# A change to a kernel

A Trainium2 kernel in Tile for eight cores. Each change is traced through the code before it is run; then its result is given, and at the end why.

## The inputs

From the reference program:

~~~python
kernel_name = 'mk_macaron_d1_jaxref_r4_9d2037'
~~~

The reference program's inputs, by name, type and shape, before any split over the cores:

~~~text
L0_attn_resid: bfloat16 [4, 1024, 256]
L0_attn_norm_w: bfloat16 [256]
L0_attn_skip_w: bfloat16 [512, 256]
L0_attn_in_w: bfloat16 [512, 256]
L0_attn_conv_w: bfloat16 [512, 4]
L0_attn_conv_b: bfloat16 [512]
L0_attn_wd1: bfloat16 [64, 512]
L0_attn_wd2: bfloat16 [512, 64]
L0_attn_wd2_b: bfloat16 [512]
L0_attn_wB: bfloat16 [16, 512]
L0_attn_wC: bfloat16 [16, 512]
L0_attn_A_log: bfloat16 [512, 16]
L0_attn_W_D: bfloat16 [512]
L0_attn_out_w: bfloat16 [256, 512]
L0_ffn_cn_w1: bfloat16 [256, 256]
L0_ffn_cn_b1: bfloat16 [256]
L0_ffn_cn_w2: bfloat16 [256, 128]
L0_ffn_cn_b2: bfloat16 [128]
L0_ffn_cn_w3: bfloat16 [128, 64]
L0_ffn_cn_b3: bfloat16 [64]
L0_ffn_cn_w4: bfloat16 [64, 1]
L0_ffn_cn_b4: bfloat16 [1]
L0_ffn_gc_w1: bfloat16 [256, 128]
L0_ffn_gc_b1: bfloat16 [128]
L0_ffn_gc_w2: bfloat16 [128, 64]
L0_ffn_gc_b2: bfloat16 [64]
L0_ffn_gc_w3: bfloat16 [64, 1]
L0_ffn_gc_b3: bfloat16 [1]
L0_ffn_adaptive_range: bfloat16 [1]
~~~

## The kernel

This version passes the check below. Lines that stand in the diff are not repeated here, as marked.

~~~python
import concourse.tile as tile
from concourse import bass, mybir
from concourse.libnrt import ArmIdentity, get_dma_mask_from_physical
from concourse.masks import make_identity
BF = mybir.dt.bfloat16
F32 = mybir.dt.float32
OP = mybir.AluOpType
AF = mybir.ActivationFunctionType
E = mybir.EngineType
GROUP = [list(range(8))]
# ... lines 11 to 18 stand in the diff
    nc = tc.nc
    V, S, G, T, Q = nc.vector, nc.scalar, nc.gpsimd, nc.tensor, nc.sync
    I = lambda k: ins["L0_" + k]
    with (
        tc.sbuf_pool(name="const", bufs=1) as cp,
        tc.sbuf_pool(name="work", bufs=2) as wp,
        tc.psum_pool(name="psum", bufs=1) as pp,
        tc.manual_schedule(engines={E.PE, E.Activation, E.DVE, E.Pool}),
    ):
        def C(shape, dtype, name):
            return cp.tile(shape, dtype, name=name)
        def PS(name, dtype=F32, shape=(128, 512)):
            return pp.tile(list(shape), dtype, name=name, tag="ps", bufs=4)
# ... lines 32 to 53 stand in the diff
        Q.dma_start(out=colb[:, 2:3], in_=I("ffn_gc_b1")[:].unsqueeze(1))
        Q.dma_start(out=colb[0:64, 3:4], in_=I("ffn_gc_b2")[:].unsqueeze(1))
        Q.dma_start(out=colb[:, 4:5], in_=I("ffn_adaptive_range")[:].unsqueeze(0).to_broadcast([128, 1]))
        w3 = load("w3", [128, 64], I("ffn_cn_w3")[:, :])
        w4c = C([65, 2], BF, "w4c")
        Q.dma_start(out=w4c[0:64, 0:1], in_=I("ffn_cn_w4")[:, :])
        Q.dma_start(out=w4c[64:65, 0:1], in_=I("ffn_cn_b4")[:].unsqueeze(0))
        Q.dma_start(out=w4c[0:64, 1:2], in_=I("ffn_gc_w3")[:, :])
        Q.dma_start(out=w4c[64:65, 1:2], in_=I("ffn_gc_b3")[:].unsqueeze(0))
# ... lines 63 to 71 stand in the diff
        Q.dma_start(out=cola[:, 26:30], in_=I("attn_W_D")[:].rearrange("(k p) -> p k", p=128))
        wdc = C([80, 512], BF, "wdc")
        Q.dma_start(out=wdc[0:64, :], in_=I("attn_wd1")[:, :])
        Q.dma_start(out=wdc[64:80, :], in_=I("attn_wC")[:, :])
# ... lines 76 to 82 stand in the diff
        sgn = C([128, 1], F32, "sgn")
        V.memset(sgn[0:64, :], 1.0)
        V.memset(sgn[64:128, :], -1.0)
        epst = C([128, 3], F32, "epst")
        V.memset(epst[:, 0:1], EPS)
        V.memset(epst[:, 1:2], EPS * EPS / (1 + EPS))
# ... lines 89 to 96 stand in the diff
        cmh = C([128, 2, 256], BF, "cmh")
        cmn = C([128, 2, 256], BF, "cmn")
        h3 = [C([65, 256], BF, f"h3{f}") for f in range(2)]
        g2 = C([65, 1], BF, "g2")
        for z in (*h3, g2):
            G.memset(z[64:65, :], 1.0)
# ... lines 103 to 108 stand in the diff
        pz = PS("pz")
        for _ in range(WARM):
            T.matmul(pz[:], zt[:, 0:128], zt[:], start=True, stop=True)
        st = C([128, 4, 6], F32, "st")
        mv = C([128, 4, 2], F32, "mv")
        rs1 = C([128, 4], F32, "rs1")
        xh = C([128, 4, 256], BF, "xh")
        t1 = C([128, 2, 512], BF, "t1")
        xT2 = C([128, 2, 512], BF, "xT2")
        msum1 = C([128, 2], F32, "msum1")
        pm = PS("pm", shape=(128, 2))
        def transp(src, hf):
            tp = PS("tp", BF, (128, 2, 256))
            for k in range(2):
                for q in range(2):
# ... lines 124 to 138 stand in the diff
            for tt in range(4):
                T.matmul(pm[:, k : k + 1], xh[:, tt, k * 128 : (k + 1) * 128], colm[:], start=tt == 0, stop=tt == 3)
        V.tensor_copy(msum1[:], pm[:])
# ... lines 142 to 149 stand in the diff
        gw3r = C([65, 128], BF, "gw3r")
        V.tensor_copy(gw3r[:], w4c[:, 1:2].to_broadcast([65, 128]))
        arf = C([128, 4], F32, "arf")
        V.tensor_scalar(arf[:, 0:1], colf[:, 4:5], sgn[:], None, OP.mult)
# ... lines 154 to 161 stand in the diff
            V.tensor_tensor(cmh[:, j, j * 128 : (j + 1) * 128], cmh[:, j, j * 128 : (j + 1) * 128], idp[:, 0, :], OP.add)
        V.tensor_scalar(cmn[:], cmh[:], -1.0, None, OP.mult)
        def gate(msum, i):
            gm = C([128, 2], BF, f"gm{i}")
            g1 = C([128, 1], BF, f"g1{i}")
            thg = C([128, 1], F32, f"thg{i}")
            off = C([128, 1], F32, f"off{i}")
            def s0():
                mg = C([128, 8, 2], F32, f"mg{i}")
                with tc.collective(replica_groups=GROUP, shared_outs=[mg[:]], sems=1) as cc:
                    inc = cc.remote_dma_broadcast_einops(mg[:], msum[:], remote_sem=cc.sems[0], repeat="R p f -> S p R f")
                    cc.wait_inc(cc.sems[0], inc, acquire=[mg[:]])
                mv4 = mg[:].rearrange("p (a b) f -> p a b f", b=2)
                V.tensor_tensor(gm[:].unsqueeze(1), mv4[:, bass.ds(pair, 1), 0, :], mv4[:, bass.ds(pair, 1), 1, :], OP.add)
            def s1():
                q1 = PS("q1", shape=(128, 1))
                for k in range(2):
                    T.matmul(q1[:], gw1[:, k, :], gm[:, k : k + 1], start=k == 0, stop=k == 1)
                S.activation(g1[:], q1[:], AF.Gelu, bias=gb1c)
            def s2():
                q2 = PS("q2", shape=(64, 1))
                T.matmul(q2[:], gw2[:], g1[:], start=True, stop=True)
                S.activation(g2[0:64, :], q2[:], AF.Gelu, bias=gb2c)
            def s3():
                q3 = PS("q3", shape=(128, 1))
                T.matmul(q3[:], gw3r[:], g2[:], start=True, stop=True)
                S.activation(thg[:], q3[:], AF.Tanh, scale=0.5)
                V.tensor_scalar(off[:], thg[:], arf[:, 2:3], arf[:, 3:4], OP.mult, OP.add)
# ... lines 190 to 216 stand in the diff
                for f in range(2):
                    p2 = PS("p2", shape=(128, 256))
                    for k in range(2):
                        T.matmul(p2[:], w2[:, k, :], h1[f][:, k, :], start=k == 0, stop=k == 1)
                    h2[f] = wp.tile([128, 256], BF, name="h2")
                    S.activation(h2[f][:], p2[:], AF.Gelu, bias=b2c)
                fill(c, 1)
                if c == 0:
                    steps[1]()
                for f in range(2):
                    p3 = PS("p3", shape=(64, 256))
                    T.matmul(p3[:], w3[:], h2[f][:], start=True, stop=True)
                    S.activation(h3[f][0:64, :], p3[:], AF.Gelu, bias=b3c)
                fill(c, 2)
                if c == 0:
                    steps[2]()
                for f in range(2):
                    p4 = PS("p4", shape=(128, 256))
                    T.matmul(p4[:], w4r[:], h3[f][:], start=True, stop=True)
                    th[f] = wp.tile([128, 256], BF, name="th")
# ... lines 237 to 257 stand in the diff
            sq = wp.tile([128, 2, 256], BF, name="sq")
            S.activation(sq[:], d, AF.Square)
            pv = PS("pv", shape=(128, 256))
            for k in range(2):
                T.matmul(pv[:], onesk[:], sq[:, k, :], start=k == 0, stop=k == 1)
            return pv
        def rpow(pv, e, scale=1.0):
            r = wp.tile([128, 256], F32, name="rst", bufs=4)
            S.activation(r[:], pv[:], AF.Abs_reciprocal_sqrt, bias=epst[:, e : e + 1], scale=scale)
            return r
        def bc(ap):
            return ap.unsqueeze(1).to_broadcast([128, 2, 256])
# ... lines 270 to 276 stand in the diff
        wbcT = C([128, 4, 32], BF, "wbcT")
        wdcT = C([128, 4, 80], BF, "wdcT")
# ... lines 279 to 297 stand in the diff
                cola[:, 26:30].unsqueeze(2).to_broadcast([128, 4, 128]),
                OP.mult,
            )
        def prep_wk(i):
            et, kd = i // 2, i % 2
            p = PS("pwk", shape=(128, 4, 128))
            T.matmul(p[:], inw[:, et, kd * 128 : (kd + 1) * 128], cdiag[:, et, :, :], start=True, stop=True)
            V.tensor_scalar(wk[:, kd, :, et * 128 : (et + 1) * 128], p[:], nw[:, kd : kd + 1], None, OP.mult)
        def prep_small():
            p = PS("pwdc", BF, (128, 4, 96))
            for et in range(4):
                T.transpose(p[:, et, 0:80], wdc[:, et * 128 : (et + 1) * 128], ident[0:80, 0:80])
                T.transpose(p[:, et, 80:96], wbr[:, et * 128 : (et + 1) * 128], ident[0:16, 0:16])
            V.tensor_copy(wdcT[:], p[:, :, 0:80])
            V.tensor_copy(wbcT[:, :, 0:16], p[:, :, 80:96])
            V.tensor_copy(wbcT[:, :, 16:32], p[:, :, 64:80])
            p = PS("pwd2", BF, (64, 512))
            for et in range(4):
                T.transpose(p[:, et * 128 : (et + 1) * 128], wd2[:, et, :], ident[:])
            V.tensor_copy(wd2T[:], p[:])
        def prep_skip():
            for kd in range(2):
                p = PS("psk", BF, (128, 4, 128))
                for et in range(4):
                    T.transpose(p[:, et, :], skw[:, et, kd * 128 : (kd + 1) * 128], ident[:])
                V.tensor_scalar(skT[:, kd, :], p[:].rearrange("p a b -> p (a b)"), nw[:, kd : kd + 1], None, OP.mult)
        def prep_out(part):
            if part < 2:
                p = PS("powc", shape=(128, 2, 256))
                for q in range(2):
                    et = part * 2 + q
                    for k in range(2):
                        T.matmul(p[:, q, :], ow[:, k, et * 128 : (et + 1) * 128], cmh[:, k, :], start=k == 0, stop=k == 1)
                S.mul(owc[:, part * 2 : part * 2 + 2, :], p[:], 2.0)
            else:
                k = part - 2
                p = PS("pow", BF, (128, 4, 128))
                for et in range(4):
                    T.transpose(p[:, et, :], ow[:, k, et * 128 : (et + 1) * 128], ident[:])
                S.copy(owT[:, :, k * 128 : (k + 1) * 128], p[:])
        base = C([128, 2, 512], F32, "base")
        pre = C([128, 2, 512], BF, "pre")
        xn = C([128, 2, 516], BF, "xn")
        xa = C([128, 2, 512], BF, "xa")
        halo = C([128, 2, 3], BF, "halo")
# ... lines 343 to 384 stand in the diff
        V.tensor_copy(halo[:], xn[:, :, 513:516])
        with tc.collective(replica_groups=GROUP, shared_outs=[hg[:, 1:9, :]], sems=1) as cc:
            inc = cc.remote_dma_broadcast_einops(hg[:, 1:9, :], halo[:].rearrange("p a b -> p (a b)"), remote_sem=cc.sems[0], repeat="R p f -> S p R f")
# ... lines 388 to 417 stand in the diff
            x_ = C([128, 512], BF, f"xs{et}")
            S.activation(x_[:], pcs[et][:], AF.Silu, bias=cbc[:, et : et + 1])
            xs.append(x_)
        def skip(et):
            pk = PS("pk")
            for kd in range(2):
                T.matmul(pk[:], skT[:, kd, et * 128 : (et + 1) * 128], xn[:, kd, 4:516], start=kd == 0, stop=kd == 1)
            z_ = C([128, 512], BF, f"zs{et}")
            S.activation(z_[:], pk[:], AF.Silu)
            zs.append(z_)
        skip(0)
        prc = PS("prc", shape=(80, 512))
        for et in range(4):
            T.matmul(prc[:], wdcT[:, et, :], xs[et][:], start=et == 0, stop=et == 3)
        rC = C([80, 512], BF, "rC")
        V.tensor_copy(rC[:], prc[:])
        pbt = PS("pbt", shape=(128, 4, 32))
        for tt in range(4):
            for et in range(4):
                T.matmul(pbt[:, tt, :], xs[et][:, tt * 128 : (tt + 1) * 128], wbcT[:, et, :], start=et == 0, stop=et == 3)
        bt2 = C([128, 4, 32, 2], BF, "bt2")
        V.tensor_copy(bt2[:], pbt[:].unsqueeze(3).to_broadcast([128, 4, 32, 2]))
        for et in range(1, 4):
            skip(et)
        delta, uT = [], []
        S.preload_act_table_set("softplus")
        for et in range(4):
            es = slice(et * 128, (et + 1) * 128)
            pd = PS("pd") if et % 2 else PY("pd")
            T.matmul(pd[:], wd2T[:, es], rC[0:64, :], start=True, stop=True)
            dl = C([128, 512], F32, f"delta{et}")
# ... lines 449 to 456 stand in the diff
            G.memset(t_[:], 0.0)
            rcg.append(t_)
        def mkdiag(i, name):
            b_ = C([128, 4, 128], BF, name)
            V.tensor_tensor(
                b_[:].rearrange("p a (b c) -> p a b c", c=2),
                ident[:].rearrange("p (b c) -> p b c", c=2).unsqueeze(1).to_broadcast([128, 4, 64, 2]),
                bt2[:, :, i, :].unsqueeze(2).to_broadcast([128, 4, 64, 2]),
                OP.mult,
            )
            return b_
        bd, cd = {}, {}
        def diags(lo, hi):
            for n in range(lo, hi):
# ... lines 471 to 477 stand in the diff
            pu = PS("pu", BF, (128, 4, 128))
            for tt in range(4):
                T.transpose(pu[:, tt, :], u[:, tt * 128 : (tt + 1) * 128], ident[:])
            ut = C([128, 4, 128], BF, f"uT{et}")
# ... lines 482 to 490 stand in the diff
        with tc.collective(replica_groups=GROUP, shared_outs=[r[:] for r in rcg], sems=len(rcg), stream="carry") as cc:
            def wait_group(g):
                cc.wait_inc(cc.sems[g], MASK_BITS, acquire=[rcg[g][:]])
            for arm in tc.SwitchCoreId([E.Pool], n=128):
                if arm.logical % 2 == 1:
                    cc.wait_entry_barrier(synchronizes=[])
                    wait_group(0)
            def expo(i):
                et, n = divmod(i, 16)
                aa[i] = wp.tile([128, 512], F32, name="a", bufs=5)
                S.activation(aa[i][:], delta[et][:], AF.Exp, scale=nA[:, et, n : n + 1])
            def outer(i):
                et, n = divmod(i, 16)
                pbs[i] = PS("pb")
                for tt in range(4):
                    T.matmul(pbs[i][:, tt * 128 : (tt + 1) * 128], uT[et][:, tt, :], bd[n][:, tt, :], start=True, stop=True)
            def mkcrep(n):
                if n not in ACTN:
                    pcr = PS("pcr")
                    T.matmul(pcr[:], sel[64:80, n, :], rC[64:80, :], start=True, stop=True)
                    S.copy(crep[:, n, :], pcr[:])
            def send(g):
                ck = wp.tile([128, NG], F32, name="ck", bufs=4)
                S.copy(ck[:], hh[g][:, :, 511])
                for arm in tc.SwitchCoreId([E.Pool], n=128):
                    if arm.logical % 2 == 0:
                        peer = ArmIdentity(int(arm) ^ 1, n=128)
                        m = get_dma_mask_from_physical(int(arm), int(peer))
                        cc.remote_dma(
# ... lines 520 to 527 stand in the diff
                if n in ACTN:
                    pht = PS("pht", BF, (128, 4, 128))
                    for tt in range(4):
                        T.transpose(pht[:, tt, :], h[:, tt * 128 : (tt + 1) * 128], ident[:])
                    hts[i] = wp.tile([128, 4, 128], BF, name="ht", bufs=3)
                    S.copy(hts[i][:], pht[:])
                else:
                    gqs[i] = wp.tile([128, 512], BF, name="gq", bufs=4)
                    G.tensor_tensor(gqs[i][:], h, crep[:, n, :], OP.mult)
            def cmul2(i):
                et, n = divmod(i, 16)
                if n in ACTN:
                    for tt in range(4):
                        T.matmul(py[et][:, tt * 128 : (tt + 1) * 128], hts[i][:, tt, :], cd[n][:, tt, :], start=False, stop=n == 15 and tt == 3)
                else:
                    T.matmul(py[et][:], ident[:], gqs[i][:], start=False, stop=n == 15)
            def close(et):
# ... lines 545 to 552 stand in the diff
                outer(i)
                mkcrep(i)
            for i in range(67):
                et, n = divmod(i, 16)
                if i < 64:
                    if n == 0:
                        py[et] = PY("py")
                        T.matmul(py[et][:], wDdiag[:, et, :], xs[et][:], start=True, stop=False)
                    if i % NG == 0:
                        hh[i // NG] = wp.tile([128, NG, 512], BF, name="hq", bufs=5)
                    if i + LA < 64:
                        expo(i + LA)
                    if i + LB < 64:
                        outer(i + LB)
                        if i + LB < 16:
                            mkcrep(i + LB)
# ... lines 569 to 576 stand in the diff
                    if n in ACTN:
# ... lines 578 to 600 stand in the diff
        msum3 = C([128, 2], F32, "msum3")
        V.tensor_tensor(msum3[:], ms4[:, 0, :], ms4[:, 1, :], OP.add)
        V.tensor_scalar(msum3[:], msum3[:], 1.0 / 1024, None, OP.mult)
        out = outs[0][:, :, :].flatten_outer_dims().rearrange("(r h p t) d -> h p r (t d)", h=2, t=2, p=128)
        px = {}
        def toks(ap, q):
# ... lines 607 to 632 stand in the diff
                cc.wait_inc(cc.sems[0], inc, acquire=[ev[:]])
            for h2 in range(2):
                Q.dma_start(out=out[f, :, h2 * 4 : (h2 + 1) * 4], in_=ev[:, h2 * 4 : (h2 + 1) * 4, :])
        steps, off = gate(msum3, 1)
        ffn(t3, steps, off, last2, post2, fill2)
~~~

## The check

Each version is built for the chip and then run in the instruction-level simulator with its race detector on. The run must end, and the outputs must be finite and agree with the reference within bounds. A version can fail by a data race, a semaphore race, a deadlock, NaN or inf, wrong values, a read of memory that it has not written, or a refusal by the build. The simulator fills memory that was never written with NaN and refuses most reads of bytes that still belong to an earlier tile. Tile gives a tile its slot at its first write; tiles of one tag take their slots in the order in which the code first writes them, while other ready work may be reordered; a deadlock over slots is found when the kernel is built. The race detector takes semaphore waits and drains, with what follows from them, as order. Queue order serves between TensorE's matmuls and transposes, except in the row-tile case below; on another engine it does not order a compute instruction's write after an earlier compute instruction's read, whatever the distance. It also counts as data races, when nothing orders them, two engines on one PSUM bank and 32-partition quadrant, reads included; two matmuls from different row tiles of one tiling mode into one bank and quadrant; and two Pool instructions in which different Q7 cores both read or both write the same 16 partitions, the cores being counted from each operand's start partition. A wait on an engine's compute instruction covers its earlier compute instructions. Most reads of SBUF or PSUM bytes last written under another tensor's name are refused, padding included.

## Change 1, to the kernel above

~~~diff
--- before.py
+++ after.py
@@ -11,8 +11,8 @@
 EPS = 1e-5
 MASK_BITS = 1
 NG = 2
-ACTN = (2, 5, 8, 10, 13, 15)
-WARM = 12
+ACTN = (1, 3, 5, 7, 9, 11, 13, 15)
+WARM = 9
 def input_shard_spec():
     return {"L0_attn_resid": (("core_a", "core_b"), "hbm", None)}
 def kernel(tc: tile.TileContext, ins: dict, outs: list) -> None:
@@ -32,22 +32,27 @@
         def PY(name, shape=(128, 512)):
             return pp.tile(list(shape), F32, name=name, tag="py", bufs=2)
         def PO(name, shape):
-            return pp.tile(list(shape), F32, name=name, tag="po", bufs=1)
+            return pp.tile(list(shape), F32, name=name, tag="po", bufs=2)
         xt = C([128, 4, 256], BF, "xt")
         xin = I("attn_resid")[0, :, :].rearrange("(t p) d -> p t d", p=128)
         Q.dma_start(out=xt[:, 0:2, :], in_=xin[:, 0:2, :])
         S.dma_start(out=xt[:, 2:4, :], in_=xin[:, 2:4, :])
-        S.preload_act_table_set("abs_reciprocal_sqrt_and_small")
+        alog = C([128, 4, 16], BF, "alog")
+        S.dma_start(out=alog[:], in_=I("attn_A_log")[:, :].rearrange("(t p) n -> p t n", p=128))
+        S.preload_act_table_set("exp_and_others")
         def load(name, shape, src):
             t = C(shape, BF, name)
             Q.dma_start(out=t[:], in_=src)
             return t
-        colb = C([128, 5], BF, "colb")
+        colb = C([128, 7], BF, "colb")
         V.memset(colb[:], 0.0)
         zt = C([128, 512], BF, "zt")
         V.memset(zt[:], 0.0)
+        cola = C([128, 30], BF, "cola")
+        cwb = cola[:, 0:16].rearrange("p (t k) -> p t k", t=4)
         w1 = load("w1", [128, 2, 256], I("ffn_cn_w1")[:, :].rearrange("(k p) m -> p k m", p=128))
-        b1 = load("b1", [1, 256], I("ffn_cn_b1")[:].unsqueeze(0))
+        Q.dma_start(out=colb[:, 5:7], in_=I("ffn_cn_b1")[:].rearrange("(k p) -> p k", p=128))
+        Q.dma_start(out=cwb, in_=I("attn_conv_w")[:, :].rearrange("(t p) k -> p t k", p=128))
         w2 = load("w2", [128, 2, 128], I("ffn_cn_w2")[:, :].rearrange("(k p) m -> p k m", p=128))
         Q.dma_start(out=colb[:, 0:1], in_=I("ffn_cn_b2")[:].unsqueeze(1))
         Q.dma_start(out=colb[0:64, 1:2], in_=I("ffn_cn_b3")[:].unsqueeze(1))
@@ -63,9 +68,6 @@
         gw1 = load("gw1", [128, 2, 128], I("ffn_gc_w1")[:, :].rearrange("(k p) m -> p k m", p=128))
         gw2 = load("gw2", [128, 64], I("ffn_gc_w2")[:, :])
         inw = load("inw", [128, 4, 256], I("attn_in_w")[:, :].rearrange("(t p) d -> p t d", p=128))
-        cola = C([128, 30], BF, "cola")
-        cwb = cola[:, 0:16].rearrange("p (t k) -> p t k", t=4)
-        Q.dma_start(out=cwb, in_=I("attn_conv_w")[:, :].rearrange("(t p) k -> p t k", p=128))
         Q.dma_start(out=cola[:, 16:18], in_=I("attn_norm_w")[:].rearrange("(k p) -> p k", p=128))
         Q.dma_start(out=cola[:, 18:22], in_=I("attn_conv_b")[:].rearrange("(k p) -> p k", p=128))
         Q.dma_start(out=cola[:, 22:26], in_=I("attn_wd2_b")[:].rearrange("(k p) -> p k", p=128))
@@ -76,7 +78,6 @@
         wbr = load("wbr", [16, 512], I("attn_wB")[:, :])
         wd2 = load("wd2", [128, 4, 64], I("attn_wd2")[:, :].rearrange("(t p) r -> p t r", p=128))
         skw = load("skw", [128, 4, 256], I("attn_skip_w")[:, :].rearrange("(t p) d -> p t d", p=128))
-        alog = load("alog", [128, 4, 16], I("attn_A_log")[:, :].rearrange("(t p) n -> p t n", p=128))
         ow = load("ow", [128, 2, 512], I("attn_out_w")[:, :].rearrange("(k p) e -> p k e", p=128))
         ident = C([128, 128], BF, "ident")
         make_identity(nc, ident[:])
@@ -89,8 +90,6 @@
         V.memset(epst[:, 2:3], EPS / 4)
         colm = C([128, 1], BF, "colm")
         V.memset(colm[:], 1.0 / 1024)
-        onesr = C([1, 256], BF, "onesr")
-        G.memset(onesr[:], 1.0)
         onesk = C([128, 128], BF, "onesk")
         G.memset(onesk[:], 1.0 / 256)
         idp = C([128, 2, 128], BF, "idp")
@@ -103,6 +102,16 @@
         hg = C([128, 9, 6], BF, "hg")
         G.memset(hg[:, 0, :], 0.0)
         G.memset(cmh[:], -0.5 / 256)
+        sel = C([80, 16, 128], BF, "sel")
+        G.tensor_copy(sel[64:80], ident[64:80, 64:80].unsqueeze(2).to_broadcast([16, 16, 128]))
+        cdiag = C([128, 4, 4, 128], BF, "cdiag")
+        for et in range(4):
+            G.tensor_tensor(
+                cdiag[:, et, :, :],
+                ident[:].unsqueeze(1).to_broadcast([128, 4, 128]),
+                cwb[:, et, :].unsqueeze(2).to_broadcast([128, 4, 128]),
+                OP.mult,
+            )
         pid = V.partition_id()
         slot = V.snap((pid % 2) * pid)
         pair = V.snap(pid // 2)
@@ -124,15 +133,23 @@
                     tt = hf * 2 + q
                     T.transpose(tp[:, k, q * 128 : (q + 1) * 128], src[:, tt, k * 128 : (k + 1) * 128], ident[:])
             return tp
+        nA = C([128, 4, 16], F32, "nA")
+        S.activation(nA[:], alog[:], AF.Exp)
+        S.preload_act_table_set("abs_reciprocal_sqrt_and_small")
         tpx = [transp(xt, hf) for hf in range(2)]
+        for tt in range(4):
+            V.bn_stats(st[:, tt, :], xt[:, tt, :])
+            if tt:
+                V.bn_aggr(mv[:, tt - 1, :], st[:, tt - 1, :])
+            if tt == 2:
+                S.activation(rs1[:, 0:2], mv[:, 0:2, 1], AF.Abs_reciprocal_sqrt, bias=epst[:, 0:1])
+        colf = C([128, 7], F32, "colf")
+        V.tensor_copy(colf[:, 4:7], colb[:, 4:7])
+        V.bn_aggr(mv[:, 3, :], st[:, 3, :])
+        S.activation(rs1[:, 2:4], mv[:, 2:4, 1], AF.Abs_reciprocal_sqrt, bias=epst[:, 0:1])
+        for tt in range(4):
+            V.tensor_scalar(xh[:, tt, :], xt[:, tt, :], mv[:, tt, 0:1], rs1[:, tt : tt + 1], OP.subtract, OP.mult)
         for hf in range(2):
-            for tt in (2 * hf, 2 * hf + 1):
-                V.bn_stats(st[:, tt, :], xt[:, tt, :])
-                V.bn_aggr(mv[:, tt, :], st[:, tt, :])
-            S.activation(rs1[:, 2 * hf : 2 * hf + 2], mv[:, 2 * hf : 2 * hf + 2, 1], AF.Abs_reciprocal_sqrt, bias=epst[:, 0:1])
-        for hf in range(2):
-            for tt in (2 * hf, 2 * hf + 1):
-                V.tensor_scalar(xh[:, tt, :], xt[:, tt, :], mv[:, tt, 0:1], rs1[:, tt : tt + 1], OP.subtract, OP.mult)
             tp = transp(xh, hf)
             V.tensor_copy(t1[:, :, hf * 256 : (hf + 1) * 256], tp[:])
         for k in range(2):
@@ -142,8 +159,7 @@
         S.preload_act_table_set("gelu_and_others")
         for hf in range(2):
             S.mul(xT2[:, :, hf * 256 : (hf + 1) * 256], tpx[hf][:], 2.0)
-        colf = C([128, 5], F32, "colf")
-        V.tensor_copy(colf[:], colb[:])
+        V.tensor_copy(colf[:, 0:4], colb[:, 0:4])
         b2c, b3c, gb1c, gb2c = colf[:, 0:1], colf[0:64, 1:2], colf[:, 2:3], colf[0:64, 3:4]
         w4r = C([65, 128], BF, "w4r")
         V.tensor_copy(w4r[:], w4c[:, 0:1].to_broadcast([65, 128]))
@@ -154,8 +170,7 @@
         V.tensor_scalar(arf[:, 1:2], arf[:, 0:1], 0.3, None, OP.mult)
         V.tensor_scalar(arf[:, 2:3], arf[:, 0:1], 0.7, None, OP.mult)
         V.tensor_scalar(arf[:, 3:4], sgn[:], 0.1, None, OP.mult)
-        w1n = C([128, 256], BF, "w1n")
-        V.tensor_scalar(w1n[:], w1[:, 1, :], -1.0, None, OP.mult)
+        G.tensor_scalar(nA[:], nA[:], -1.0, None, OP.mult)
         V.tensor_scalar(idp[:, 0, :], ident[:], 0.5, None, OP.mult)
         V.tensor_scalar(idp[:, 1, :], ident[:], -0.5, None, OP.mult)
         for j in range(2):
@@ -190,27 +205,17 @@
             return [s0, s1, s2, s3], off
         H = [slice(0, 256), slice(256, 512)]
         def ffn(t, steps, off, last, post, fill):
-            p1 = [None, None]
             mm = [None, None]
-            def open1(f, done):
-                p1[f] = PY("p1", (128, 2, 256))
-                for m in range(2):
-                    ms = slice(m * 128, (m + 1) * 128)
-                    T.matmul(p1[f][:, m, :], b1[:, ms], onesr[:], start=m == 0, stop=False)
-                    for k in range(2):
-                        T.matmul(p1[f][:, m, :], w1[:, k, ms], t[:, k, H[f]], start=False, stop=done and m == 1 and k == 1)
-            for f in range(2):
-                open1(f, True)
             for c in range(3):
                 h1, h2, th = {}, {}, {}
                 for f in range(2):
-                    if c:
-                        for m in range(2):
-                            ms = slice(m * 128, (m + 1) * 128)
-                            T.matmul(p1[f][:, m, :], w1[:, 0, ms], mm[f][:, 1, :], start=False, stop=False)
-                            T.matmul(p1[f][:, m, :], w1n[:, ms], mm[f][:, 0, :], start=False, stop=m == 1)
+                    p1 = PY("p1", (128, 2, 256))
                     h1[f] = wp.tile([128, 2, 256], BF, name="h1")
-                    S.activation(h1[f][:], p1[f][:], AF.Gelu)
+                    for m in range(2):
+                        for k in range(2):
+                            T.matmul(p1[:, m, :], w1[:, k, m * 128 : (m + 1) * 128], t[:, k, H[f]], start=k == 0, stop=k == 1)
+                    for m in range(2):
+                        S.activation(h1[f][:, m, :], p1[:, m, :], AF.Gelu, bias=colf[:, 5 + m : 6 + m])
                 if c == 0:
                     steps[0]()
                 fill(c, 0)
@@ -237,21 +242,18 @@
                     S.activation(th[f][:], p4[:], AF.Tanh, scale=0.5)
                     if c == 0 and f == 0:
                         steps[3]()
-                if c < 2:
-                    for f in range(2):
-                        open1(f, False)
                 for f in range(2):
                     cs = wp.tile([128, 256], BF, name="cs")
                     V.tensor_scalar(cs[:], th[f][:], arf[:, 1:2], off[:], OP.mult, OP.add)
                     mm[f] = wp.tile([128, 2, 256], BF, name="mm", bufs=4)
                     V.tensor_tensor(mm[f][:], t[:, :, H[f]], cs[:].unsqueeze(1).to_broadcast([128, 2, 256]), OP.mult)
                     if c == 2:
+                        fill(3, f)
                         last(f, mm[f])
-                if c < 2:
-                    for f in range(2):
+                    else:
                         V.tensor_tensor(t[:, 0, H[f]], t[:, 0, H[f]], mm[f][:, 1, :], OP.add)
                         V.tensor_tensor(t[:, 1, H[f]], t[:, 1, H[f]], mm[f][:, 0, :], OP.subtract)
-                else:
+                if c == 2:
                     for f in range(2):
                         post(f)
         def variance(d):
@@ -270,7 +272,6 @@
         cwf = C([128, 30], F32, "cwf")
         nw = C([128, 2], F32, "nw")
         cbc, dbc = cwf[:, 18:22], cwf[:, 22:26]
-        cdiag = C([128, 4, 4, 128], BF, "cdiag")
         wDdiag = C([128, 4, 128], BF, "wDdiag")
         wk = C([128, 2, 4, 512], BF, "wk")
         skT = C([128, 2, 512], BF, "skT")
@@ -279,19 +280,9 @@
         wd2T = C([64, 512], BF, "wd2T")
         owT = C([128, 4, 256], BF, "owT")
         owc = C([128, 4, 256], BF, "owc")
-        sel = C([80, 16, 128], BF, "sel")
-        nA = C([128, 4, 16], F32, "nA")
         def pool_prep():
             G.tensor_copy(cwf[:], cola[:])
             G.tensor_scalar(nw[:], cwf[:, 16:18], float((1 + EPS) ** -0.5), None, OP.mult)
-            for et in range(4):
-                G.tensor_tensor(
-                    cdiag[:, et, :, :],
-                    ident[:].unsqueeze(1).to_broadcast([128, 4, 128]),
-                    cwb[:, et, :].unsqueeze(2).to_broadcast([128, 4, 128]),
-                    OP.mult,
-                )
-            G.tensor_copy(sel[64:80], ident[64:80, 64:80].unsqueeze(2).to_broadcast([16, 16, 128]))
             G.tensor_tensor(
                 wDdiag[:],
                 ident[:].unsqueeze(1).to_broadcast([128, 4, 128]),
@@ -343,42 +334,42 @@
         hz = C([128, 2, 3], BF, "hz")
         d2 = {}
         def open_d(f):
-            if f == 0:
-                d2["p"] = PO("d2", (128, 2, 2, 256))
-            d = d2["p"]
+            d = d2[f] = PO("d2", (128, 2, 256))
             for k in range(2):
                 ks = slice(k * 128, (k + 1) * 128)
                 for j in range(2):
-                    T.matmul(d[:, f, k, :], cmh[:, j, ks], xT2[:, j, H[f]], start=j == 0 and k == 0, stop=False)
-                    T.matmul(d[:, f, k, :], cmh[:, j, ks], t1[:, j, H[f]], start=False, stop=False)
+                    T.matmul(d[:, k, :], cmh[:, j, ks], xT2[:, j, H[f]], start=j == 0 and k == 0, stop=False)
+                    T.matmul(d[:, k, :], cmh[:, j, ks], t1[:, j, H[f]], start=False, stop=False)
         todo = list(range(8))
         def fill1(c, s):
             if c == 0 and s == 0:
                 pool_prep()
-            if c > 0 or s == 2:
+            if c < 2 or (c, s) == (2, 0):
                 prep_wk(todo.pop(0))
                 if (c, s) == (1, 1):
                     prep_wk(todo.pop(0))
             if c == 2 and s == 0:
                 for f in range(2):
                     G.tensor_tensor(base[:, :, H[f]], xT2[:, :, H[f]], t1[:, :, H[f]], OP.add)
-            if c == 2 and s > 0:
-                open_d(s - 1)
+            if (c, s) == (2, 1):
+                open_d(0)
+            if (c, s) == (3, 0):
+                open_d(1)
         mlast = {}
         def last1(f, m):
-            d = d2["p"]
+            d = d2[f]
             for k in range(2):
                 ks = slice(k * 128, (k + 1) * 128)
-                T.matmul(d[:, f, k, :], cmh[:, 0, ks], m[:, 1, :], start=False, stop=False)
-                T.matmul(d[:, f, k, :], cmn[:, 1, ks], m[:, 0, :], start=False, stop=k == 1)
+                T.matmul(d[:, k, :], cmh[:, 0, ks], m[:, 1, :], start=False, stop=False)
+                T.matmul(d[:, k, :], cmn[:, 1, ks], m[:, 0, :], start=False, stop=k == 1)
             mlast[f] = m
         pvs = {}
         def post1(f):
             if f == 0:
                 S.preload_act_table_set("abs_reciprocal_sqrt_and_small")
-            pv = variance(d2["p"][:, f])
+            pv = variance(d2[f][:])
             s2 = rpow(pv, 1)
-            V.tensor_tensor(xn[:, :, 4 + f * 256 : 260 + f * 256], d2["p"][:, f], bc(s2[:]), OP.mult)
+            V.tensor_tensor(xn[:, :, 4 + f * 256 : 260 + f * 256], d2[f][:], bc(s2[:]), OP.mult)
             pvs[f] = pv
         steps, off = gate(msum1, 0)
         ffn(t1, steps, off, last1, post1, fill1)
@@ -388,30 +379,35 @@
             cc.wait_inc(cc.sems[0], inc, acquire=[hg[:, 1:9, :]])
         for f in range(2):
             r2 = rpow(pvs[f], 2, scale=0.25)
-            V.tensor_tensor(xa[:, :, H[f]], d2["p"][:, f], bc(r2[:]), OP.mult)
+            V.tensor_tensor(xa[:, :, H[f]], d2[f][:], bc(r2[:]), OP.mult)
         for f in range(2):
             m = mlast[f]
             G.tensor_tensor(base[:, 0, H[f]], base[:, 0, H[f]], m[:, 1, :], OP.add)
             G.tensor_tensor(base[:, 1, H[f]], base[:, 1, H[f]], m[:, 0, :], OP.subtract)
             G.tensor_tensor(pre[:, :, H[f]], base[:, :, H[f]], xa[:, :, H[f]], OP.add)
         S.preload_act_table_set("silu_and_others")
+        pcs = [PS("pc0"), PS("pc1"), PY("pc2"), PY("pc3")]
+        def conv(f, et):
+            es = slice(et * 128, (et + 1) * 128)
+            for s in range(4):
+                lo = s if f == 0 else 256
+                for kd in range(2):
+                    T.matmul(
+                        pcs[et][:, lo : (f + 1) * 256], wk[:, kd, 3 - s, es], xn[:, kd, 4 + lo - s : 4 + (f + 1) * 256 - s],
+                        start=f == 0 and s == 0 and kd == 0, stop=False,
+                    )
+        for et in range(4):
+            conv(0, et)
         prep_small()
         prep_skip()
         V.tensor_copy(hz[:], hg[:, bass.ds(slot, 1), :].rearrange("p o (a b) -> p (o a) b", a=2))
-        pcs = [PS("pc0"), PS("pc1"), PY("pc2"), PY("pc3")]
-        for f in range(2):
-            for et in range(4):
-                es = slice(et * 128, (et + 1) * 128)
-                for s in range(4):
-                    lo = s if f == 0 else 256
-                    for kd in range(2):
-                        T.matmul(
-                            pcs[et][:, lo : (f + 1) * 256], wk[:, kd, 3 - s, es], xn[:, kd, 4 + lo - s : 4 + (f + 1) * 256 - s],
-                            start=f == 0 and s == 0 and kd == 0, stop=False,
-                        )
+        for et in range(3):
+            conv(1, et)
         xs, zs = [], []
         for et in range(4):
             es = slice(et * 128, (et + 1) * 128)
+            if et == 1:
+                conv(1, 3)
             for s in range(1, 4):
                 for kd in range(2):
                     T.matmul(pcs[et][:, 0:s], wk[:, kd, 3 - s, es], hz[:, kd, 3 - s : 3], start=False, stop=s == 3 and kd == 1)
@@ -449,8 +445,6 @@
             S.activation(dl[:], pd[:], AF.Softplus, bias=dbc[:, et : et + 1])
             delta.append(dl)
         S.preload_act_table_set("exp_and_others")
-        S.activation(nA[:], alog[:], AF.Exp)
-        S.mul(nA[:], nA[:], -1.0)
         rcg = []
         for g in range(64 // NG):
             t_ = C([128, NG], F32, f"rcg{g}")
@@ -471,7 +465,7 @@
                 bd[n] = mkdiag(n, f"bd{n}")
                 if n in ACTN:
                     cd[n] = mkdiag(16 + n, f"cd{n}")
-        diags(0, 6)
+        diags(0, 4)
         def mku(et):
             u = wp.tile([128, 512], BF, name="u")
             V.tensor_tensor(u[:], delta[et][:], xs[et][:], OP.mult)
@@ -482,9 +476,9 @@
             (V.tensor_copy if et == 0 else S.copy)(ut[:], pu[:])
             uT.append(ut)
         mku(0)
-        diags(6, 16)
+        diags(4, 6)
         crep = C([128, 16, 512], BF, "crep")
-        pd3 = PO("pd3", (128, 2, 512))
+        pd3 = [PO("pd3", (128, 2, 256)) for _ in range(2)]
         NGR = 64 // NG
         yz, py, aa, pbs, hh, hts, gqs = [], {}, {}, {}, {}, {}, {}
         LA, LB = 3, 2
@@ -520,8 +514,10 @@
                             rcg[g][:], ck[:], remote_sem=cc.sems[g], pid=peer.pa.pnc,
                             routing_id=peer.pa.rid, dma_engine_mask=m & -m,
                         )
-                    elif g + 1 < NGR:
-                        wait_group(g + 1)
+            def arrive(g):
+                for arm in tc.SwitchCoreId([E.Pool], n=128):
+                    if arm.logical % 2 == 1:
+                        wait_group(g)
             def cmul1(i):
                 et, n = divmod(i, 16)
                 h = hh[i // NG][:, i % NG, :]
@@ -545,8 +541,9 @@
                 y_ = C([128, 512], BF, f"yz{et}")
                 V.tensor_tensor(y_[:], py[et][:], zs[et][:], OP.mult)
                 yz.append(y_)
-                for k in range(2):
-                    T.matmul(pd3[:, k, :], owc[:, et, k * 128 : (k + 1) * 128], y_[:], start=False, stop=et == 3)
+                for f in range(2):
+                    for k in range(2):
+                        T.matmul(pd3[f][:, k, :], owc[:, et, k * 128 : (k + 1) * 128], y_[:, H[f]], start=False, stop=et == 3 and k == 1)
             for i in range(LA):
                 expo(i)
             for i in range(LB):
@@ -569,8 +566,8 @@
                     V.tensor_tensor_scan(hh[i // NG][:, i % NG, :], aa.pop(i)[:], pbs.pop(i)[:], rcg[i // NG][:, i % NG : i % NG + 1], OP.mult, OP.add)
                 if 0 <= i - 3 < 64:
                     cmul2(i - 3)
-                    if (i - 3) % 16 == 15:
-                        close((i - 3) // 16)
+                if i - 5 >= 0 and (i - 5) % 16 == 15 or i == 66:
+                    close((i - 5) // 16)
                 if i < 64 and i % NG == NG - 1:
                     send(i // NG)
                 if i < 64:
@@ -578,23 +575,28 @@
                         pass
                     else:
                         cmul1(i)
+                if i % NG == NG - 2 and i // NG + 1 < NGR:
+                    arrive(i // NG + 1)
+                if et == 0 and n < 10:
+                    diags(n + 6, n + 7)
                 if 0 <= i - 1 < 64 and (i - 1) % 16 in ACTN:
                     cmul1(i - 1)
                 if i < 48 and n == 8:
                     mku(et + 1)
-                if i in (9, 11, 13, 14):
-                    prep_out((9, 11, 13, 14).index(i))
+                if i in (16, 17, 18, 19):
+                    prep_out((16, 17, 18, 19).index(i))
                 if i == 15:
-                    for k in range(2):
-                        for j in range(2):
-                            T.matmul(pd3[:, k, :], cmh[:, j, k * 128 : (k + 1) * 128], pre[:, j, :], start=j == 0, stop=False)
+                    for f in range(2):
+                        for k in range(2):
+                            for j in range(2):
+                                T.matmul(pd3[f][:, k, :], cmh[:, j, k * 128 : (k + 1) * 128], pre[:, j, H[f]], start=j == 0 and k == 0, stop=False)
         S.preload_act_table_set("abs_reciprocal_sqrt_and_small")
         t3 = C([128, 2, 512], BF, "t3")
         ms4 = C([128, 2, 2], F32, "ms4")
         for f in range(2):
-            pv = variance(pd3[:, :, H[f]])
+            pv = variance(pd3[f][:])
             r3 = rpow(pv, 0)
-            V.tensor_tensor(t3[:, :, H[f]], pd3[:, :, H[f]], bc(r3[:]), OP.mult)
+            V.tensor_tensor(t3[:, :, H[f]], pd3[f][:], bc(r3[:]), OP.mult)
         S.preload_act_table_set("gelu_and_others")
         for f in range(2):
             V.tensor_reduce(ms4[:, f, :], t3[:, :, H[f]], mybir.AxisListType.X, OP.add)
@@ -607,26 +609,25 @@
             return ap.rearrange("p (a b) -> p b a", b=2)[:, q, :]
         def fill2(c, s):
             if c == 2 and s > 0:
-                if s == 1:
-                    px["p"] = PO("px", (128, 2, 2, 256))
                 for f in (s - 1,):
+                    px[f] = PO("px", (128, 2, 256))
                     for q in range(2):
                         for et in range(4):
-                            T.matmul(px["p"][:, f, q, :], toks(yz[et][:, H[f]], q), owT[:, et, :], start=et == 0 and q == 0, stop=False)
+                            T.matmul(px[f][:, q, :], toks(yz[et][:, H[f]], q), owT[:, et, :], start=et == 0 and q == 0, stop=False)
                         for k in range(2):
                             ks = slice(k * 128, (k + 1) * 128)
-                            T.matmul(px["p"][:, f, q, ks], toks(pre[:, k, H[f]], q), idp[:, 0, :], start=False, stop=False)
-                            T.matmul(px["p"][:, f, q, ks], toks(t3[:, k, H[f]], q), idp[:, 0, :], start=False, stop=False)
+                            T.matmul(px[f][:, q, ks], toks(pre[:, k, H[f]], q), idp[:, 0, :], start=False, stop=False)
+                            T.matmul(px[f][:, q, ks], toks(t3[:, k, H[f]], q), idp[:, 0, :], start=False, stop=False)
         def last2(f, m):
-            p = px["p"]
+            p = px[f]
             for q in range(2):
-                T.matmul(p[:, f, q, 0:128], toks(m[:, 1, :], q), idp[:, 0, :], start=False, stop=False)
-                T.matmul(p[:, f, q, 128:256], toks(m[:, 0, :], q), idp[:, 1, :], start=False, stop=q == 1)
+                T.matmul(p[:, q, 0:128], toks(m[:, 1, :], q), idp[:, 0, :], start=False, stop=False)
+                T.matmul(p[:, q, 128:256], toks(m[:, 0, :], q), idp[:, 1, :], start=False, stop=q == 1)
         def post2(f):
-            p = px["p"]
+            p = px[f]
             ob = C([128, 2, 256], BF, f"ob{f}")
-            V.tensor_copy(ob[:, 0, :], p[:, f, 0, :])
-            S.copy(ob[:, 1, :], p[:, f, 1, :])
+            V.tensor_copy(ob[:, 0, :], p[:, 0, :])
+            S.copy(ob[:, 1, :], p[:, 1, :])
             ev = C([128, 8, 512], BF, f"ev{f}")
             with tc.collective(replica_groups=GROUP, shared_outs=[ev[:]], sems=1) as cc:
                 inc = cc.remote_dma_broadcast_einops(ev[:], ob[:].rearrange("p a b -> p (a b)"), remote_sem=cc.sems[0], repeat="R p f -> S p R f")
~~~

### Trace

**Step 1. The hunks in order.**
- `ACTN` becomes the eight odd n; `WARM` 12 to 9.
- `PO` becomes two slots; its tiles shrink from 4 KiB to 2 KiB. `alog` loads from the S queue, with an Exp table first. `colb` is 7 wide, `cola`/`cwb` come earlier, and `b1`, `onesr`, `w1n` go.
- `sel` and `cdiag` are built early on Pool; `nA` early on S, negated on Pool.
- Bn order changes; `colf` is filled in two parts.
- `ffn` loses `open1`; `p1` is fresh per (c, f), and the bias moves into Gelu.
- `d2`, `pd3`, `px` become per-f tiles; `fill1` has a new timetable and a call `fill(3, f)`.
- Conv is split around the prep blocks.
- `nA` leaves the scan prologue; `diags` are spread; `arrive` is split from `send`; `close` and `prep_out` come later.

**Step 2. PSUM space.** ps 4 × 2 KiB, py 2 × 2 KiB, po 2 × (2·256·4 = 2 KiB): eight banks of 2 KiB, the whole 16 KiB. It fits exactly, as 4 + 2 + 2 did before.

**Step 3. Early loads and columns.** Do `colf` readers find written bytes? `colb` is memset, then columns 4 and 5:7 arrive by DMA on lines above `V.tensor_copy(colf[:, 4:7], colb[:, 4:7])`; 0:4 is copied later, before the first ffn. Biases `colf[:, 5 + m : 6 + m]` give columns 5 and 6, and `"(k p) -> p k"` puts b1[m·128+p] there, matching output partition p of half m. They are F32 [128,1] operands for S. `cwb` is loaded before `cdiag` reads it, and only columns 0:16 are read. `cwf` copies all of `cola` after its other DMAs are in the text. All written.

**Step 4. Pool block.** `sel[64:80]` starts at partition 64, so its core 0 reads `ident` rows 64–79, where a `cdiag` instruction uses core 4. Is this pair unordered? The Trainium skill says consecutive Pool instructions are no barrier between Q7 cores. The printed code shows no explicit wait between the two; ordering rests on Tile's generated semaphores, whose output is unseen. The old `pool_prep` had the same pair adjacent, cdiag, sel, wDdiag, and the new order sel, cdiag is of one kind with sel, wDdiag. This is a residual risk rather than a finding. The true dependency, `make_identity` before both, is a RAW that Tile tracks.

**Step 5. nA.** S writes `nA` from `alog` with the Exp set preloaded, then reloads the rsqrt set before `rs1`. `G.tensor_scalar(nA[:], nA[:], -1.0, ...)` is SBUF to SBUF, legal on Pool. `expo` reads it long after. Nothing is left open.

**Step 6. Bn loop by hand.** tt=0: stats 0. tt=1: stats 1, aggr 0. tt=2: stats 2, aggr 1, then S reads `mv[:, 0:2, 1]`, both written. tt=3: stats 3, aggr 2. After: aggr 3, then S reads 2:4. `xh` follows.

**Step 7. p1 accumulation.** Matmuls: m0k0 start, m0k1, m1k0 start, m1k1, one bank. The second start clears the bits of half 0; does half 0 lose data? The Trainium skill's PSUM page says that `first_mm` clears bits, not data, and half 0 gets no later matmul. The S reads follow all four. At c=1 the matmul reads `t`, already updated by V with the two halves of `mm`; formerly old t plus W·mm was summed. The same sum holds up to a bf16 rounding that `t` had anyway. Slots: six p1 in two py slots, each freed by its Gelu.

**Step 8. fill1 count.** (0,0),(0,1),(0,2),(1,0),(1,1) twice,(1,2),(2,0): eight pops from eight entries. The first `prep_wk` comes after `pool_prep()`, which writes `nw`. Can the ring stall? At c=0 T writes pwk, p2, p2, pwk: four slots. V drains pwk only after the collective's `gm`, but the collective needs only `msum`, made earlier. No cycle.

**Step 9. d2 and px.** `open_d(0)` at (2,1), `open_d(1)` at (3,0), before `last(0)`; `last1(1)` comes later. Start only at j=0,k=0; k=1 finds clear bits and overwrites. Stop is at k=1. `fill2(3, f)` does nothing. `px[0]`, `px[1]` open at (2,1),(2,2). po order is d2, d2, pd3, pd3, px, px: the `xa` reads free d2 before i=15, and the t3 reads free pd3 before px.

**Step 10. Conv split.** pc0, pc1 hold two ps slots across `prep_small` and `prep_skip`, which need pwdc, pwd2, psk, psk. Is there a deadlock? pvs are read by `r2` before pc0, so two slots remain. psk reuses the slots of pwdc and pwd2, drained by V, whose copies need nothing later on T. This needs allocation from a free pool, which is how Tile assigns slots; a strict ring would block on pc0. Bits: conv(0,et) starts the bank with s=0, columns 0:256; conv(1,et) writes 256:512 with clear bits, overwriting first. conv(1,3) is issued at et==1, before the Silu of pc3 at et=3. With `lo = s` conv(0) reads xn from column 4, a written one.

**Step 11. Diags.** Before the loop bd 0..5 exist; iteration i adds i+6 up to i=9, so 15 is last. outer(i+2) at i=4 needs bd[6], made at i=0; at i=13 bd[15], made at i=9. cd[7] is made at i=1, used at i=10.

**Step 12. ACTN change.** crep is written for even n only, and `G.tensor_tensor` uses it for even n only. ht for n lives from i+1 to i+3 and cmul2 comes before the next cmul1; three slots suffice. gq: at most two live of four. Two more cd tiles add 2 KiB, against w1n, b1, onesr gone at 0.5 KiB each; growth is small.

**Step 13. arrive.** At i=0 `arrive(1)`, at i=2 `arrive(2)`, at i=60 `arrive(31)`; i=62 gives 32, excluded. With group 0 earlier, each of 32 is waited on once. scan(2g) follows arrive(g), emitted at 2g−2. Does Pool on an odd core now block too soon? At i=0 it waits for the peer's send(1), after the peer's scan(3). Even cores enter no such wait, so they advance; the odd core's `cmul1(2)` only waits. No cycle.

**Step 14. close and pd3.** `i - 5` ends in 15 at i=20, 36, 52; i=66 gives close(61//16 = 3) after cmul2(63). py[2] opens at i=32, after close(0) at 20. owc 0:2 is made at i=16, 2:4 at 17; pd3 starts at i=15. Each pd3[f] starts once (j=0,k=0) and stops at et=3,k=1. H is defined above.

**Step 15. Weighing.** No fault was found. The riskiest new access is psk's slot with pc0 and pc1 held, closed by `V.tensor_copy(wdcT[:], p[:, :, 0:80])` and its neighbours, which free the pwdc slot; next is the Pool pair of step 4. The forecast is a pass.

Verdict before the run: it passes the check (chance of passing: 82 in 100).

### Result

The version passed the check.

## Why change 1 passed

A near version deadlocked:

~~~text
concourse.bass_interp.DeadlockException: Deadlock detected!
Tile yz3_6270 (needed by I-6271, InstTensorTensor from kernel.py::542) is waiting for a slot of tag 'yz3' (without tag= or offset=, a tile's tag is its name) of pool 'const' (bufs=1); all of that tag's slots are held by yz3_5364.
If the tiles on a line above must be live at the same time, raise bufs= for their tag or give some of them another tag.
Core 0, ins I-6272, InstMatmult from kernel.py::546 deadlocked waiting for instruction I-6271, InstTensorTensor from kernel.py::542 to complete in instruction I-6272
[cut]
~~~

From that version to this one:

~~~diff
--- before.py
+++ after.py
@@ -568,5 +568,5 @@
                     cmul2(i - 3)
                 if i - 5 >= 0 and (i - 5) % 16 == 15 or i == 66:
-                    close((i - 4) // 16)
+                    close((i - 5) // 16)
                 if i < 64 and i % NG == NG - 1:
                     send(i // NG)
~~~

The place that could most easily have broken is which `et` the delayed `close` receives. The call runs at i = 20, 36, 52 and, through `or i == 66`, at 66. With `close((i - 5) // 16)` these give 0, 1, 2, 3. `cmul2` of each tile's n = 15 runs at i = 18, 34, 50, 66, earlier or on the line above, so each `py[et]` is complete, and every `yz{et}` is made once.

The near version's `(i - 4) // 16` gives 1, 2, 3, 3. `y_ = C([128, 512], BF, f"yz{et}")` then asks for `yz3` twice, at i = 52 and 66, in a pool with one slot per tag. That matches `yz3_6270` waiting while `yz3_5364` holds the slot. `yz` is then [yz1, yz2, first yz3, second yz3], so `fill2` still reads the first yz3 as `yz[2]`, in matmuls behind `close`'s own. Those later reads are likely what keeps the slot: I-6272 waits for I-6271, which waits for a release later on the TensorE queue.

The deciding rule is one slot per tag in a `bufs=1` pool for tiles that pass no `bufs=` of their own, with a tile's name as its tag where it has no `tag=` or `offset=`; it is stated by the message and the code's `cp`. The build finds this, so no program reaches a chip.

The trace in hindsight. The forecast was right. Step 14 decides it: it takes the trips 20, 36, 52 and 66, and works out `61//16 = 3`; it states close(0) at 20 and leaves 31//16 = 1 and 47//16 = 2 unwritten.

Step 13 is false in "Does Pool on an odd core now block too soon? At i=0 it waits for the peer's send(1)". By default `cc.wait_inc` executes nothing and holds no engine, inside a Switch arm too; later accesses of the acquired `rcg[g]`, such as the scan, wait for the count. Its conclusion, no cycle, stands.

Step 4 left the Pool pair's ordering to the builder's unseen output, and step 10 rested the slot choice beside pc0 and pc1 on Tile's allocation from a free pool. The pass settles both in the build and simulator, not on a chip.

To carry over. When a loop's closing call is delayed by some trips, evaluate its index at every trip that fires, the extra last one included, and check that each per-index tile of a one-slot pool is made exactly once.
